# Second message-passing layer: stage lags shortened on the Pool and Vector engines, with the group-sum matmuls and the `side` and `acc` updates moved

A Trainium2 kernel in raw Bass, reviewed for correctness before it was run.

## The reference

~~~python
import numpy as np
import jax
import jax.numpy as jnp
def _softmax(x, axis=-1):
    return jax.nn.softmax(x, axis=axis)
def _gelu(x):
    return jax.nn.gelu(x, approximate=True)
def _silu(x):
    return jax.nn.silu(x)
def _sigmoid(x):
    return jax.nn.sigmoid(x)
def _layernorm(x, axis=-1, eps=1e-05):
    m = jnp.mean(x, axis=axis, keepdims=True)
    v = jnp.var(x, axis=axis, keepdims=True)
    return (x - m) / jnp.sqrt(v + eps)
def _scatter_add(tgt, idx, src, axis=0):
    return tgt.at[idx].add(src)
def _segment_sum(src, seg, n):
    return jax.ops.segment_sum(src, seg, n)
kernel_name = 'mk_gnn_resnorm_d2_gnn_r8_65d094'
def setup_inputs(seed: int=0):
    np.random.seed(seed)
    _w = jnp.asarray
    def _rec_inputs():
        import jax
        import jax.numpy as jnp
        _gk = jax.random.key(seed)
        x = -0.0005121 + 1.001 * jax.random.normal(jax.random.fold_in(_gk, 1), (12500, 32), jnp.float32)
        src = jax.random.randint(jax.random.fold_in(_gk, 2), (400000,), 0, 12500, jnp.int32)
        dst = jnp.minimum((12500 * jax.random.uniform(jax.random.fold_in(_gk, 3), (400000,)) ** 2.0).astype(jnp.int32), 99999)
        _o = jnp.argsort(dst, stable=True)
        src = src[_o]
        dst = dst[_o]
        edge_attr_3 = 0.000844983 + 0.999762 * jax.random.normal(jax.random.fold_in(_gk, 11), (400000, 3), jnp.float32)
        edge_attr_4 = 0.000398945 + 1.00003 * jax.random.normal(jax.random.fold_in(_gk, 12), (400000, 4), jnp.float32)
        edge_weight = jax.random.uniform(jax.random.fold_in(_gk, 14), (400000,), jnp.float32, 0.0, 1)
        return (x, src, dst, edge_attr_3, edge_attr_4, edge_weight)
    x, src, dst, edge_attr_3, edge_attr_4, edge_weight = _rec_inputs()
    def _L0_gnn_setup():
        import jax, jax.numpy as jnp
        import numpy as np
        N_NODES = 12500
        N_EDGES = 200000
        IN_DIM = 32
        HID = 64
        OUT_DIM = 32
        EDGE_DIM = 4
        key = jax.random.key(seed)
        ks = jax.random.split(key, 12)
        x = jax.random.normal(ks[0], (N_NODES, IN_DIM), dtype=jnp.float32)
        edge_index = jax.random.randint(ks[1], (2, N_EDGES), 0, N_NODES, dtype=jnp.int32)
        edge_attr = jax.random.normal(ks[2], (N_EDGES, EDGE_DIM), dtype=jnp.float32)
        def lin(k, fan_in, fan_out):
            kw, kb = jax.random.split(k)
            bound = 1.0 / np.sqrt(fan_in)
            W = jax.random.uniform(kw, (fan_in, fan_out), minval=-bound, maxval=bound, dtype=jnp.float32)
            b = jax.random.uniform(kb, (fan_out,), minval=-bound, maxval=bound, dtype=jnp.float32)
            return (W, b)
        W1, b1 = lin(ks[3], 2 * IN_DIM, HID)
        W2, b2 = lin(ks[4], HID, 2 * HID)
        W3, b3 = lin(ks[5], 2 * HID, HID)
        W4, b4 = lin(ks[6], HID, OUT_DIM)
        return {'x': x, 'edge_index': edge_index, 'edge_attr': edge_attr, 'W1': W1, 'b1': b1, 'W2': W2, 'b2': b2, 'W3': W3, 'b3': b3, 'W4': W4, 'b4': b4}
    _L0_gnn_all = _L0_gnn_setup()
    _L0_gnn_in = {k: v for k, v in _L0_gnn_all.items() if k in ('W1', 'b1', 'W2', 'b2', 'W3', 'b3', 'W4', 'b4')}
    del _L0_gnn_all
    def _L1_gnn_setup():
        import jax, jax.numpy as jnp
        import numpy as np
        from math import factorial, pi, sqrt
        MUL = 8
        RS = [(MUL, 0), (MUL, 1)]
        N_NODES = 2500
        N_EDGES = 80000
        FEAT_DIM = sum((m * (2 * l + 1) for m, l in RS))
        R_DIM = sum((mo * mi * (2 * min(lo, li) + 1) for mo, lo in RS for mi, li in RS))
        HIDDEN = 64
        def _cg(j1, j2, j3, m1, m2, m3):
            if m1 + m2 != m3:
                return 0.0
            f = factorial
            pre = sqrt((2 * j3 + 1) * f(j3 + j1 - j2) * f(j3 - j1 + j2) * f(j1 + j2 - j3) / f(j1 + j2 + j3 + 1))
            pre *= sqrt(f(j3 + m3) * f(j3 - m3) * f(j1 - m1) * f(j1 + m1) * f(j2 - m2) * f(j2 + m2))
            kmin = max(0, j2 - j3 - m1, j1 - j3 + m2)
            kmax = min(j1 + j2 - j3, j1 - m1, j2 + m2)
            s = 0.0
            for k in range(kmin, kmax + 1):
                s += (-1) ** k / (f(k) * f(j1 + j2 - j3 - k) * f(j1 - m1 - k) * f(j2 + m2 - k) * f(j3 - j2 + m1 + k) * f(j3 - j1 - m2 + k))
            return pre * s
        def _w3j_complex(l1, l2, l3):
            w = np.zeros((2 * l1 + 1, 2 * l2 + 1, 2 * l3 + 1))
            for m1 in range(-l1, l1 + 1):
                for m2 in range(-l2, l2 + 1):
                    m3 = -(m1 + m2)
                    if abs(m3) <= l3:
                        w[m1 + l1, m2 + l2, m3 + l3] = (-1) ** (l1 - l2 - m3) / sqrt(2 * l3 + 1) * _cg(l1, l2, l3, m1, m2, -m3)
            return w
        def _A(l):
            A = np.zeros((2 * l + 1, 2 * l + 1), dtype=complex)
            A[l, l] = 1.0
            for m in range(1, l + 1):
                A[l + m, l + m] = (-1) ** m / sqrt(2)
                A[l + m, l - m] = 1.0 / sqrt(2)
                A[l - m, l - m] = 1j / sqrt(2)
                A[l - m, l + m] = -1j * (-1) ** m / sqrt(2)
            return A
        def real_w3j(l1, l2, l3):
            wc = _w3j_complex(l1, l2, l3).astype(complex)
            wr = np.einsum('abc,ma,nb,oc->mno', wc, _A(l1).conj(), _A(l2).conj(), _A(l3).conj())
            i = int(np.argmax(np.abs(wr)))
            ph = wr.flat[i] / abs(wr.flat[i])
            wr = wr / ph
            assert np.abs(wr.imag).max() < 1e-10
            return np.real(wr).astype(np.float32)
        _W3J = {}
        for _mo, _lo in RS:
            for _mi, _li in RS:
                for _lf in range(abs(_lo - _li), _lo + _li + 1):
                    if (_lo, _lf, _li) not in _W3J:
                        _W3J[_lo, _lf, _li] = jnp.asarray(real_w3j(_lo, _lf, _li))
        _NORM = []
        for _mo, _lo in RS:
            _num = sum((mi * (2 * min(_lo, li) + 1) for mi, li in RS))
            _NORM.append(sqrt(4.0 * pi) * sqrt(2.0 * _lo + 1.0) / sqrt(_num))
        _F_OFFS = [0] + list(np.cumsum([mi * (2 * li + 1) for mi, li in RS]))
        def spherical_harmonics(rel_vec):
            r = rel_vec / jnp.linalg.norm(rel_vec, axis=-1, keepdims=True)
            x, y, z = (r[:, 0], r[:, 1], r[:, 2])
            y0 = jnp.full_like(x, 0.5 / sqrt(pi))[:, None]
            c1 = sqrt(3.0 / (4.0 * pi))
            y1 = c1 * jnp.stack([y, z, x], axis=-1)
            c2a = 0.5 * sqrt(15.0 / pi)
            c2b = 0.25 * sqrt(5.0 / pi)
            c2c = 0.25 * sqrt(15.0 / pi)
            y2 = jnp.stack([c2a * x * y, c2a * y * z, c2b * (3.0 * z * z - 1.0), c2a * x * z, c2c * (x * x - y * y)], axis=-1)
            return jnp.concatenate([y0, y1, y2], axis=-1)
        key = jax.random.key(seed)
        ks = jax.random.split(key, 6)
        features = jax.random.normal(ks[0], (N_NODES, FEAT_DIM), dtype=jnp.float32)
        abs_distances = jax.random.uniform(ks[1], (N_EDGES,), dtype=jnp.float32, minval=0.1, maxval=1.0)
        rel_vec = jax.random.normal(ks[2], (N_EDGES, 3), dtype=jnp.float32)
        edge_index = jax.random.randint(ks[3], (2, N_EDGES), 0, N_NODES, dtype=jnp.int32)
        w1 = jax.random.normal(ks[4], (1, HIDDEN), dtype=jnp.float32)
        b1 = jnp.zeros((HIDDEN,), jnp.float32)
        w2 = jax.random.normal(ks[5], (HIDDEN, R_DIM), dtype=jnp.float32) / sqrt(HIDDEN)
        b2 = jnp.zeros((R_DIM,), jnp.float32)
        return {'features': features, 'abs_distances': abs_distances, 'rel_vec': rel_vec, 'edge_index': edge_index, 'w1': w1, 'b1': b1, 'w2': w2, 'b2': b2}
    _L1_gnn_all = _L1_gnn_setup()
    _L1_gnn_in = {k: v for k, v in _L1_gnn_all.items() if k in ('w1', 'b1', 'w2', 'b2')}
    del _L1_gnn_all
    return {'x': x, 'src': src, 'dst': dst, 'edge_attr_3': edge_attr_3, 'edge_attr_4': edge_attr_4, 'edge_weight': edge_weight, 'L0_gnn_W1': _L0_gnn_in['W1'], 'L0_gnn_b1': _L0_gnn_in['b1'], 'L0_gnn_W2': _L0_gnn_in['W2'], 'L0_gnn_b2': _L0_gnn_in['b2'], 'L0_gnn_W3': _L0_gnn_in['W3'], 'L0_gnn_b3': _L0_gnn_in['b3'], 'L0_gnn_W4': _L0_gnn_in['W4'], 'L0_gnn_b4': _L0_gnn_in['b4'], 'L1_gnn_w1': _L1_gnn_in['w1'], 'L1_gnn_b1': _L1_gnn_in['b1'], 'L1_gnn_w2': _L1_gnn_in['w2'], 'L1_gnn_b2': _L1_gnn_in['b2']}
def reference(x, src, dst, edge_attr_3, edge_attr_4, edge_weight, L0_gnn_W1, L0_gnn_b1, L0_gnn_W2, L0_gnn_b2, L0_gnn_W3, L0_gnn_b3, L0_gnn_W4, L0_gnn_b4, L1_gnn_w1, L1_gnn_b1, L1_gnn_w2, L1_gnn_b2):
    import jax
    import jax.numpy as jnp
    def _L0_gnn_ref(x, edge_index, edge_attr, W1, b1, W2, b2, W3, b3, W4, b4):
        import jax, jax.numpy as jnp
        import numpy as np
        N_NODES = 12500
        N_EDGES = 200000
        IN_DIM = 32
        HID = 64
        OUT_DIM = 32
        EDGE_DIM = 4
        j_idx = edge_index[0]
        i_idx = edge_index[1]
        x_j = x[j_idx]
        x_i = x[i_idx]
        msg = jnp.concatenate([x_i, x_j - x_i], axis=-1)
        h = jax.nn.relu(msg @ W1 + b1)
        h = jax.nn.relu(h @ W2 + b2)
        h = jax.nn.relu(h @ W3 + b3)
        m = h @ W4 + b4
        s = jax.ops.segment_sum(m, i_idx, num_segments=N_NODES)
        cnt = jax.ops.segment_sum(jnp.ones((m.shape[0],), m.dtype), i_idx, num_segments=N_NODES)
        return s / jnp.maximum(cnt, 1.0)[:, None]
    def _L1_gnn_ref(features, abs_distances, rel_vec, edge_index, w1, b1, w2, b2):
        import jax, jax.numpy as jnp
        import numpy as np
        from math import factorial, pi, sqrt
        MUL = 8
        RS = [(MUL, 0), (MUL, 1)]
        N_NODES = 2500
        N_EDGES = 80000
        FEAT_DIM = sum((m * (2 * l + 1) for m, l in RS))
        R_DIM = sum((mo * mi * (2 * min(lo, li) + 1) for mo, lo in RS for mi, li in RS))
        HIDDEN = 64
        def _cg(j1, j2, j3, m1, m2, m3):
            if m1 + m2 != m3:
                return 0.0
            f = factorial
            pre = sqrt((2 * j3 + 1) * f(j3 + j1 - j2) * f(j3 - j1 + j2) * f(j1 + j2 - j3) / f(j1 + j2 + j3 + 1))
            pre *= sqrt(f(j3 + m3) * f(j3 - m3) * f(j1 - m1) * f(j1 + m1) * f(j2 - m2) * f(j2 + m2))
            kmin = max(0, j2 - j3 - m1, j1 - j3 + m2)
            kmax = min(j1 + j2 - j3, j1 - m1, j2 + m2)
            s = 0.0
            for k in range(kmin, kmax + 1):
                s += (-1) ** k / (f(k) * f(j1 + j2 - j3 - k) * f(j1 - m1 - k) * f(j2 + m2 - k) * f(j3 - j2 + m1 + k) * f(j3 - j1 - m2 + k))
            return pre * s
        def _w3j_complex(l1, l2, l3):
            w = np.zeros((2 * l1 + 1, 2 * l2 + 1, 2 * l3 + 1))
            for m1 in range(-l1, l1 + 1):
                for m2 in range(-l2, l2 + 1):
                    m3 = -(m1 + m2)
                    if abs(m3) <= l3:
                        w[m1 + l1, m2 + l2, m3 + l3] = (-1) ** (l1 - l2 - m3) / sqrt(2 * l3 + 1) * _cg(l1, l2, l3, m1, m2, -m3)
            return w
        def _A(l):
            A = np.zeros((2 * l + 1, 2 * l + 1), dtype=complex)
            A[l, l] = 1.0
            for m in range(1, l + 1):
                A[l + m, l + m] = (-1) ** m / sqrt(2)
                A[l + m, l - m] = 1.0 / sqrt(2)
                A[l - m, l - m] = 1j / sqrt(2)
                A[l - m, l + m] = -1j * (-1) ** m / sqrt(2)
            return A
        def real_w3j(l1, l2, l3):
            wc = _w3j_complex(l1, l2, l3).astype(complex)
            wr = np.einsum('abc,ma,nb,oc->mno', wc, _A(l1).conj(), _A(l2).conj(), _A(l3).conj())
            i = int(np.argmax(np.abs(wr)))
            ph = wr.flat[i] / abs(wr.flat[i])
            wr = wr / ph
            assert np.abs(wr.imag).max() < 1e-10
            return np.real(wr).astype(np.float32)
        _W3J = {}
        for _mo, _lo in RS:
            for _mi, _li in RS:
                for _lf in range(abs(_lo - _li), _lo + _li + 1):
                    if (_lo, _lf, _li) not in _W3J:
                        _W3J[_lo, _lf, _li] = jnp.asarray(real_w3j(_lo, _lf, _li))
        _NORM = []
        for _mo, _lo in RS:
            _num = sum((mi * (2 * min(_lo, li) + 1) for mi, li in RS))
            _NORM.append(sqrt(4.0 * pi) * sqrt(2.0 * _lo + 1.0) / sqrt(_num))
        _F_OFFS = [0] + list(np.cumsum([mi * (2 * li + 1) for mi, li in RS]))
        def spherical_harmonics(rel_vec):
            r = rel_vec / jnp.linalg.norm(rel_vec, axis=-1, keepdims=True)
            x, y, z = (r[:, 0], r[:, 1], r[:, 2])
            y0 = jnp.full_like(x, 0.5 / sqrt(pi))[:, None]
            c1 = sqrt(3.0 / (4.0 * pi))
            y1 = c1 * jnp.stack([y, z, x], axis=-1)
            c2a = 0.5 * sqrt(15.0 / pi)
            c2b = 0.25 * sqrt(5.0 / pi)
            c2c = 0.25 * sqrt(15.0 / pi)
            y2 = jnp.stack([c2a * x * y, c2a * y * z, c2b * (3.0 * z * z - 1.0), c2a * x * z, c2c * (x * x - y * y)], axis=-1)
            return jnp.concatenate([y0, y1, y2], axis=-1)
        src, dst = (edge_index[0], edge_index[1])
        R = jax.nn.relu(abs_distances[:, None] @ w1 + b1) @ w2 + b2
        Y = spherical_harmonics(rel_vec)
        Fj = features[src]
        E = Fj.shape[0]
        msg_blocks = []
        r_off = 0
        for i, (mo, lo) in enumerate(RS):
            acc = jnp.zeros((E, mo, 2 * lo + 1), dtype=features.dtype)
            for j, (mi, li) in enumerate(RS):
                n_lf = 2 * min(lo, li) + 1
                sz = mo * mi * n_lf
                Rb = R[:, r_off:r_off + sz].reshape(E, mo, mi, n_lf)
                r_off += sz
                Fb = Fj[:, _F_OFFS[j]:_F_OFFS[j + 1]].reshape(E, mi, 2 * li + 1)
                for k, lf in enumerate(range(abs(lo - li), lo + li + 1)):
                    C = _W3J[lo, lf, li]
                    Yf = Y[:, lf * lf:(lf + 1) * (lf + 1)]
                    acc = acc + _NORM[i] * jnp.einsum('euv,ef,evi,ofi->euo', Rb[..., k], Yf, Fb, C)
            msg_blocks.append(acc.reshape(E, -1))
        msg = jnp.concatenate(msg_blocks, axis=-1)
        out = jnp.zeros((features.shape[0], msg.shape[1]), dtype=features.dtype)
        out = out.at[dst].add(msg)
        return out
    edge_index = jnp.stack([src, dst])
    x = _layernorm(x + _L0_gnn_ref(x, edge_index, edge_attr_4, L0_gnn_W1, L0_gnn_b1, L0_gnn_W2, L0_gnn_b2, L0_gnn_W3, L0_gnn_b3, L0_gnn_W4, L0_gnn_b4), axis=-1)
    x = _layernorm(x + _L1_gnn_ref(x, edge_weight, edge_attr_3, edge_index, L1_gnn_w1, L1_gnn_b1, L1_gnn_w2, L1_gnn_b2), axis=-1)
    return x
_drawn_inputs = setup_inputs
def setup_inputs(seed=0):
    import zlib
    import numpy as np
    out = dict(_drawn_inputs(seed))
    spreads = {'L1_gnn_b1': (0.0, 0.1), 'L1_gnn_b2': (0.0, 0.1)}
    factors = {'L0_gnn_W1': 2.773, 'L0_gnn_b1': 8.0}
    for name, (base, spread) in spreads.items():
        noise = np.random.default_rng([zlib.crc32(name.encode()), seed]).standard_normal(out[name].shape)
        drawn = base * np.exp(spread * noise) if base else spread * noise
        out[name] = jnp.asarray(drawn.astype(out[name].dtype))
    for name, factor in factors.items():
        out[name] = (out[name] * factor).astype(out[name].dtype)
    return out
~~~

## The kernel before

This version passed the check below.

Parts that the change does not touch are left out, as marked.

~~~python
import concourse.bass as bass
from concourse import mybir
from contextlib import ExitStack
from math import factorial, pi, sqrt
FP32 = mybir.dt.float32
I32 = mybir.dt.int32
U32 = mybir.dt.uint32
ALU = mybir.AluOpType
ACT = mybir.ActivationFunctionType
AX = mybir.AxisListType
NODES, EDGES = 12500, 400000
D, H, H2 = 32, 64, 128
MUL, RH = 8, 64
P = 128
TILES = EDGES // P
GT = 5
GE = GT * P
GROUPS = TILES // GT
W = 64
U = 5
BLOCKS = GROUPS // U
NQ, NC = 125, 100
RQ = TILES // NQ
GQ = GROUPS // NQ
PADN = NODES + W
SPLIT = 3
ROWS = 24
CH = (40 - ROWS) * 16 // P
TILE_LAG = 3
EPS = 1e-5
# ... lines 31 to 42 left out
def spread(ap, axis, n):
# ... lines 44 to 46 left out
    return ap.broadcast_to(shape)
def turns(eng, lag):
    peeled = 2 if lag else 1
    for b in range(peeled):
# ... lines 51 to 57 left out
def live(b, k, lag):
    return not isinstance(b, int) or 0 <= b * U + k - lag < GROUPS
def slot(k, lag):
    return (k - lag) % U
def wait_groups(eng, sem, sweep, count, per_group=1):
    if not isinstance(count, int) or count > 0:
        eng.wait_ge(sem, (sweep * GROUPS + count) * per_group)
def wait_slot(eng, sem, sweep, b, k, lag, dmas=1):
    rounds = b + (k - lag) // U + 1
    if not isinstance(rounds, int) or rounds > 0:
        eng.wait_ge(sem[slot(k, lag)], (sweep * BLOCKS + rounds) * (16 * dmas))
def build(nc, t, out):
    ctx = ExitStack()
    with ctx:
        def sb(c, name, shape, dt=FP32):
            return c.enter_context(nc.sbuf_tensor(name, shape, dt))
        def pb(c, name):
            return c.enter_context(nc.psum_tensor(name, [128, 512], FP32))
        def sem(name):
            return ctx.enter_context(nc.semaphore(name))
        a_table = nc.dram_tensor("a_table", [PADN, H], FP32, kind="Internal").ap()
        b_table = nc.dram_tensor("b_table", [NODES, H], FP32, kind="Internal").ap()
        x1_table = nc.dram_tensor("x1_table", [NODES, D], FP32, kind="Internal").ap()
        base_dram = nc.dram_tensor("base_dram", [1, GROUPS], FP32, kind="Internal").ap()
        span_dram = nc.dram_tensor("span_dram", [1, NQ], FP32, kind="Internal").ap()
# ... lines 83 to 117 left out
        with setup:
# ... lines 119 to 157 left out
            with nc.Block() as block:
                @block.sync
                def _(sp):
# ... lines 161 to 185 left out
                    sp.wait_ge(ab_copied, NB4)
                    sp.dma_start(a_table[0:NODES, :].rearrange("(q c) h -> q (c h)", q=NQ), ab[:, 0, :]).then_inc(tables_out, 16)
                    sp.dma_start(b_table.rearrange("(q c) h -> q (c h)", q=NQ), ab[:, 1, :]).then_inc(tables_out, 16)
                    sp.dma_start(a_table[NODES:PADN, :], zero[:, :]).then_inc(tables_out, 16)
                    sp.wait_ge(tables_out, 48)
                @block.gpsimd
                def _(pool):
                    nc.gpsimd.memset(ident[:, :], 0.0).then_inc(setup_ids, 1)
                    nc.gpsimd.memset(sum16[:, :, :], 1.0).then_inc(sum16_step, 1)
                    nc.gpsimd.iota(iota_i[:, :], pattern=[[1, W]], base=0, channel_multiplier=0).then_inc(setup_ids, 1)
                    nc.gpsimd.iota(iotc_i[:, :], pattern=[[0, 1]], base=0, channel_multiplier=1).then_inc(setup_ids, 1)
                    pool.wait_ge(setup_ids, 3)
                    nc.gpsimd.affine_select(out=ident[:, :], in_=ident[:, :], compare_op=ALU.not_equal, fill=1.0,
                                            base=0, pattern=[[-1, P]], channel_multiplier=1).then_inc(setup_ids, 1)
                    pool.wait_ge(sum16_step, 1)
                    nc.gpsimd.affine_select(out=sum16[:, :, :], in_=sum16[:, :, :], compare_op=ALU.is_ge, fill=0.0,
                                            base=16 * (ROWS - MUL), pattern=[[P, CH], [-16, D]], channel_multiplier=1).then_inc(sum16_step, 1)
                    pool.wait_ge(sum16_step, 2)
                    nc.gpsimd.affine_select(out=sum16[:, :, :], in_=sum16[:, :, :], compare_op=ALU.is_ge, fill=0.0,
                                            base=15 - 16 * (ROWS - MUL), pattern=[[-P, CH], [16, D]], channel_multiplier=-1).then_inc(sum16_step, 1)
                @block.scalar
                def _(act):
# ... lines 208 to 282 left out
                def _(pe):
# ... lines 284 to 286 left out
                    def columns(b):
# ... lines 288 to 290 left out
                        for j in range(4):
                            last = nc.tensor.matmul(ps[2 + b % 2][0:NQ, j * 2 * H:(j + 1) * 2 * H],
                                                    x_t[:, b % 2, j * NQ:(j + 1) * NQ], w1_ab[:, :], start=True, stop=True)
                        last.then_inc(ab_made, 1)
                    for b in range(NB4):
                        if b >= 2:
                            pe.wait_ge(xt_copied, b - 1)
                        for j in range(4):
                            c = 4 * b + j
                            last = nc.tensor.transpose(ps[b % 2][0:D, j * NQ:(j + 1) * NQ],
                                                       x_nodes[:, c * D:(c + 1) * D], ident[0:NQ, 0:NQ])
                        last.then_inc(xt_made, 1)
                        if b >= 1:
                            columns(b - 1)
# ... lines 305 to 308 left out
                    for b in range(2 * 7):
# ... lines 310 to 312 left out
                        for j in range(min(4, RQ - 4 * (b % 7))):
                            k = 4 * (b % 7) + j
                            last = nc.tensor.transpose(ps[b % 2][:, j * NQ:(j + 1) * NQ], rows[:, k * P:(k + 1) * P],
                                                       ident[0:NQ, 0:NQ])
                        last.then_inc(idx_tr, 1)
        acc = sb(ctx, "acc", [H + 1, PADN])
        gathers_begun = sem("gathers_begun")
        def move_windows(dve, swept):
            nc.vector.tensor_scalar(dst_rel[:, :], dst_rel[:, :], float(-W), None, ALU.add)
            nc.vector.tensor_scalar(base_col[:, :], base_col[:, :], float(W), None, ALU.add)
            nc.vector.tensor_scalar(base_i[:, :], base_i[:, :], W, NODES, ALU.add, ALU.min).then_inc(swept, 1)
        l0 = ExitStack()
        with l0:
# ... lines 326 to 356 left out
            with nc.Block() as block:
                @block.sync
                def _(sp):
                    dst_rows = t["dst"].unsqueeze(0)
                    sweeps = sp.value_load(sweeps_i[0:1, 0:1], min_val=1, max_val=256)
                    with sp.Fori(0, sweeps) as s:
                        sp.wait_ge(swept, s + 1)
                        for b, k in turns(sp, 0):
# ... lines 365 to 369 left out
                            base = sp.value_load(base_i[0:1, bass.ds(g, 1)], min_val=0, max_val=NODES)
                            sp.dma_start(a_win[:, k, :], a_table[bass.ds(base, W), :]).then_inc(a_win_in[k], 16)
                @block.gpsimd
                def _(pool):
                    sweeps = pool.value_load(sweeps_i[0:1, 0:1], min_val=1, max_val=256)
                    with pool.Fori(0, sweeps) as s:
                        pool.wait_ge(swept, s + 1)
                        for b, k in turns(pool, 0):
                            g = b * U + k
                            wait_groups(pool, idx_ready, s, g + 1)
                            wait_groups(pool, h1_made, s, g - U + 1)
                            pool.sem_inc(gathers_begun, 1)
                            for j in range(GT):
# ... lines 383 to 387 left out
                def _(act):
                    sweeps = act.value_load(sweeps_i[0:1, 0:1], min_val=1, max_val=256)
                    with act.Fori(0, sweeps) as s:
                        act.wait_ge(swept, s + 1)
                        for b, k in turns(act, 4):
                            g = b * U + k
                            if live(b, k, 0):
                                wait_slot(act, b_rows_in, s, b - 1, k, 0, GT)
                                nc.scalar.activation(idx[:, k, :], src_f[:, bass.ds(g * GT, GT)], ACT.Copy).then_inc(idx_ready, 1)
                            if live(b, k, 2):
                                z = slot(k, 2)
                                wait_groups(act, h1_made, s, g - 2 + 1)
                                wait_groups(act, h2_made, s, g - 2 - U + 1)
                                for (lo, hi), ps in zip(halves, ps_h1):
                                    last = nc.scalar.activation(h1[:, z, lo * P:hi * P], ps[0:H, 0:(hi - lo) * P], ACT.Relu)
                                last.then_inc(h1_relu, 1)
                            if live(b, k, 3):
                                z = slot(k, 3)
                                wait_groups(act, h2_made, s, g - 3 + 1)
                                wait_groups(act, h3_made, s, g - 3 - U + 1)
                                for (lo, hi), ps in zip(halves, ps_h2):
                                    last = nc.scalar.activation(h2[:, z, lo * P:hi * P], ps[:, 0:(hi - lo) * P], ACT.Relu,
                                                                bias=b2_col[:, :])
                                last.then_inc(h2_relu, 1)
                            if live(b, k, 4):
                                z = slot(k, 4)
                                wait_groups(act, h3_biased, s, g - 4 + 1)
                                wait_groups(act, sum_made, s, g - 4 - U + 1)
                                nc.scalar.activation(h3[:, z, :, 0:H], h3_raw[:, z, :].rearrange("p (j h) -> p j h", j=GT),
                                                     ACT.Relu).then_inc(h3_relu, 1)
                @block.tensor
                def _(pe):
                    sweeps = pe.value_load(sweeps_i[0:1, 0:1], min_val=1, max_val=256)
                    with pe.Fori(0, sweeps) as s:
                        pe.wait_ge(swept, s + 1)
                        for b, k in turns(pe, 3):
                            g = b * U + k
                            if live(b, k, 0):
# ... lines 426 to 429 left out
                                for (lo, hi), ps in zip(halves, ps_h1):
# ... lines 431 to 433 left out
                                    last = nc.tensor.matmul(ps[0:H, 0:(hi - lo) * P], a_win[:, k, :], pick_t[:, k, lo * P:hi * P],
                                                            start=False, stop=True)
                                last.then_inc(h1_made, 1)
                            if live(b, k, 1):
                                z = slot(k, 1)
                                wait_groups(pe, h1_relu, s, g - 1 + 1)
                                wait_groups(pe, h2_relu, s, g - 1)
                                for (lo, hi), ps in zip(halves, ps_h2):
                                    last = nc.tensor.matmul(ps[:, 0:(hi - lo) * P], w2_sb[:, :], h1[:, z, lo * P:hi * P],
                                                            start=True, stop=True)
                                last.then_inc(h2_made, 1)
                            if live(b, k, 2):
                                z = slot(k, 2)
                                wait_groups(pe, h2_relu, s, g - 2 + 1)
                                wait_groups(pe, h3_biased, s, g - 2)
                                for j in range(GT):
                                    last = nc.tensor.matmul(ps_h3[:, j * H:(j + 1) * H], h2[:, z, j * P:(j + 1) * P], w3_sb[:, :],
                                                            start=True, stop=True)
                                last.then_inc(h3_made, 1)
                            if live(b, k, 3):
                                z = slot(k, 3)
                                wait_groups(pe, h3_relu, s, g - 3 + 1)
                                wait_groups(pe, pick_made, s, g - 3 + 1)
                                wait_groups(pe, sum_added, s, g - 3)
                                if isinstance(b, int) and b == 0:
                                    pe.wait_ge(cleared, 2)
                                for j in range(GT):
                                    last = nc.tensor.matmul(ps_sum[0:H + 1, 0:W], h3[:, z, j, :], pick[:, z, j, :],
                                                            start=(j == 0), stop=(j == GT - 1))
                                last.then_inc(sum_made, 1)
                @block.vector
                def _(dve):
# ... lines 466 to 470 left out
                    with dve.Fori(0, sweeps) as s:
                        dve.wait_ge(swept, s + 1)
                        for b, k in turns(dve, 4):
                            g = b * U + k
                            if live(b, k, 0):
                                wait_slot(dve, dst_t_in, s, b, k, 0)
                                wait_groups(dve, h1_made, s, g - U + 1)
                                nc.vector.tensor_scalar(pick_t[:, k, :], dst_t[:, k, :], base_col[:, bass.ds(g, 1)], None,
                                                        ALU.is_equal).then_inc(pick_t_made, 1)
                                wait_groups(dve, sum_made, s, g - U + 1)
                                nc.vector.tensor_tensor(pick[:, k], spread(dst_rel[:, bass.ds(g * GT, GT)], 2, W),
                                                        spread(iota_row[:, :], 1, GT), ALU.is_equal).then_inc(pick_made, 1)
                            if live(b, k, 3):
# ... lines 484 to 486 left out
                                nc.vector.tensor_tensor(h3_raw[:, z, :].rearrange("p (j h) -> p j h", j=GT),
                                                        ps_h3[:, 0:GT * H].rearrange("p (j h) -> p j h", j=GT),
                                                        spread(b3_bc[:, :], 1, GT), ALU.add).then_inc(h3_biased, 1)
                            if live(b, k, 4):
                                base = dve.value_load(base_i[0:1, bass.ds(g - 4, 1)], min_val=0, max_val=NODES)
                                wait_groups(dve, sum_made, s, g - 4 + 1)
                                wait_groups(dve, sum_added, s, g - 4)
                                nc.vector.tensor_tensor(acc[:, bass.ds(base, W)], acc[:, bass.ds(base, W)],
                                                        ps_sum[0:H + 1, 0:W], ALU.add).then_inc(sum_added, 1)
                        wait_groups(dve, sum_added, s, GROUPS)
                        move_windows(dve, swept)
        def node_step(last):
            step = ExitStack()
            n_out = D if last else D + 1
            tag = "1" if last else "0"
            chunks = [(c, min(15, NC - c)) for c in range(0, NC, 15)]
            with step:
# ... lines 504 to 513 left out
                with nc.Block() as block:
# ... lines 515 to 534 left out
                    def _(dve):
# ... lines 536 to 550 left out
                        link(nc.vector.tensor_tensor(sq[:, :, :], yd, yd, ALU.mult))
                        nc.vector.tensor_reduce(stat[:, 1, :], sq[:, :, :], AX.X, ALU.add).then_inc(spread_made, 1)
                        dve.wait_ge(root_made, 1)
                        link(nc.vector.reciprocal(stat[:, 3, :], stat[:, 2, :]))
# ... lines 555 to 564 left out
        with prep:
# ... lines 566 to 577 left out
            with nc.Block() as block:
# ... lines 579 to 583 left out
                def _(pe):
                    pe.wait_ge(attr_in, 16)
                    for m, (n, c, k0, kn) in enumerate(turns_n):
                        if m >= 2:
                            pe.wait_ge(axis_copied, m - 1)
                        for k in range(k0, k0 + kn):
                            last = nc.tensor.transpose(ps[m % 2][:, (k - k0) * NQ:(k - k0 + 1) * NQ], attr_rows[:, k, :, c],
                                                       ident[0:NQ, 0:NQ])
                        last.then_inc(axis_turned, 1)
                @block.scalar
                def _(act):
# ... lines 595 to 597 left out
                def _(dve):
# ... lines 599 to 609 left out
                    link(nc.vector.tensor_tensor(part[:, :], unit[:, 2, :], unit[:, 2, :], ALU.mult))
                    nc.vector.tensor_tensor(norm[:, :], norm[:, :], part[:, :], ALU.add).then_inc(squares_made, 1)
                    dve.wait_ge(norm_made, 1)
                    link(nc.vector.reciprocal(norm[:, :], norm[:, :]))
                    link(nc.vector.tensor_tensor(unit[:, :, :], unit[:, :, :], spread(norm[:, :], 1, 3), ALU.mult))
        l1 = ExitStack()
        with l1:
# ... lines 617 to 634 left out
            ps_sum = pb(l1, "ps_sum1")
            np_place = [ps_np[i][:, 0:CH * W] for i in (0, 1, 0, 1, 2)]
            weight_in = [sem(f"weight_in{u}") for u in range(U)]
            f_rows_in = [sem(f"f_rows_in{u}") for u in range(U)]
# ... lines 639 to 649 left out
            vec_made = sem("vec_made")
            summed = sem("summed")
            along_made = sem("along_made")
            out0_copied = sem("out0_copied")
            side_made = sem("side_made")
            np_made = sem("np_made")
            np_copied = sem("np_copied")
            sum_made = sem("sum_made1")
            sum_added = sem("sum_added1")
            swept = sem("swept1")
            def wait_tile(eng, sem, sweep, g, j):
                if not isinstance(g, int) or g >= 0:
                    eng.wait_ge(sem, (sweep * GROUPS + g) * GT + (j + 1))
            def wait_sums(eng, sweep, g, half):
                if not isinstance(g, int) or g >= 0:
                    eng.wait_ge(summed, (sweep * GROUPS + g) * 2 + (half + 1))
            with nc.Block() as block:
                @block.sync
                def _(sp):
                    weights = t["edge_weight"].unsqueeze(0)
                    sweeps = sp.value_load(sweeps_i[0:1, 0:1], min_val=1, max_val=256)
                    with sp.Fori(0, sweeps) as s:
                        sp.wait_ge(swept, s + 1)
                        for b, k in turns(sp, 0):
                            g = b * U + k
                            wait_tile(sp, r_made, s, g - U, GT - 1)
                            sp.dma_start(hid[0:RH + 1, k, :], weights[:, bass.ds(g * GE, GE)].broadcast_to([RH + 1, GE]))\
                                .then_inc(weight_in[k], 16)
                @block.gpsimd
                def _(pool):
                    sweeps = pool.value_load(sweeps_i[0:1, 0:1], min_val=1, max_val=256)
                    with pool.Fori(0, sweeps) as s:
                        pool.wait_ge(swept, s + 1)
                        for b, k in turns(pool, 5):
                            g = b * U + k
                            if live(b, k, 3):
                                z = slot(k, 3)
                                wait_groups(pool, n5_made, s, g - 3 + 1)
                                wait_groups(pool, f_copied, s, g - 3 + 1)
                                wait_tile(pool, r_used, s, g - 3 - U, GT - 1)
                                wait_groups(pool, vec_made, s, g - 3)
                                nc.gpsimd.tensor_tensor(cross[:, 0], f5[:, z, :, 2:5, :], spread(n5[:, z, :, 1:4], 3, MUL), ALU.mult)
                                nc.gpsimd.tensor_tensor(cross[:, 1], f5[:, z, :, 1:4, :], spread(n5[:, z, :, 2:5], 3, MUL), ALU.mult)\
                                    .then_inc(cross_made, 1)
                                wait_groups(pool, cross_made, s, g - 3 + 1)
                                nc.gpsimd.tensor_tensor(vec_in[:, z, :, :, 1, :], cross[:, 0], cross[:, 1], ALU.subtract).then_inc(vec_made, 1)
                            if live(b, k, 0):
                                wait_groups(pool, idx_ready, s, g + 1)
                                wait_groups(pool, f_copied, s, g - U + 1)
                                pool.sem_inc(gathers_begun, 1)
                            for j in range(GT if live(b, k, 0) else 0):
                                nc.gpsimd.indirect_dma_start(
                                    out=f_rows[:, k, j, :], out_offset=None, in_=x1_table,
                                    in_offset=bass.IndirectOffsetOnAxis(ap=idx[:, k, j:j + 1], axis=0),
                                ).then_inc(f_rows_in[k], 16)
                            if live(b, k, 5):
                                z = slot(k, 5)
                                wait_groups(pool, summed, s, g - 5 + 1, 2)
                                wait_groups(pool, sum_made, s, g - 5 - U + 1)
                                nc.gpsimd.tensor_tensor(side[:, z, :, MUL:D].rearrange("p j (u o) -> p j u o", o=3),
                                                        spread(sums[:, z, :, 0:MUL], 3, 3), spread(n5[:, z, :, 0:3], 2, MUL),
                                                        ALU.mult).then_inc(along_made, 1)
                @block.scalar
                def _(act):
                    sweeps = act.value_load(sweeps_i[0:1, 0:1], min_val=1, max_val=256)
                    with act.Fori(0, sweeps) as s:
                        act.wait_ge(swept, s + 1)
                        for b, k in turns(act, 5):
                            g = b * U + k
                            if live(b, k, 0):
                                wait_slot(act, f_rows_in, s, b - 1, k, 0, GT)
                                nc.scalar.activation(idx[:, k, :], src_f[:, bass.ds(g * GT, GT)], ACT.Copy).then_inc(idx_ready, 1)
                            if live(b, k, 1):
                                z = slot(k, 1)
                                wait_groups(act, along_made, s, g - 1 - U + 1)
                                nv = unit[:, :, bass.ds(g * GT - GT, GT)].rearrange("p o j -> p j o")
                                nc.scalar.copy(n5[:, z, :, 0:3], nv)
                                nc.scalar.copy(n5[:, z, :, 3:5], nv[:, :, 0:2]).then_inc(n5_made, 1)
                            if live(b, k, 2):
                                z = slot(k, 2)
                                wait_slot(act, f_rows_in, s, b, k, 2, GT)
                                wait_tile(act, r_used, s, g - 2 - U, GT - 1)
                                f1 = f_rows[:, z, :, MUL:D].rearrange("p j (v o) -> p j o v", v=MUL)
                                nc.scalar.copy(mix_in[:, z, :, 0, :], f_rows[:, z, :, 0:MUL])
                                nc.scalar.copy(f5[:, z, :, 0:3, :], f1)
                                nc.scalar.copy(f5[:, z, :, 3:5, :], f1[:, :, 0:2, :])
                                nc.scalar.copy(vec_in[:, z, :, :, 0, :], f1).then_inc(f_copied, 1)
                                wait_slot(act, weight_in, s, b, k, 2)
                                nc.scalar.activation(hid[0:RH + 1, z, :], hid[0:RH + 1, z, :], ACT.Relu, bias=r_b1[:, :], scale=r_w1[:, :])\
                                    .then_inc(hid_made, 1)
                            if live(b, k, 3):
                                z = slot(k, 3)
                                wait_groups(act, picked, s, g - 3)
                                for j in range(GT):
                                    mm = nc.scalar.activation(gap2[:, j, :], iota_row[:, :], ACT.Square, scale=-1.0,
                                                              bias=dst_rel[:, bass.ds(g * GT + (j - 3 * GT), 1)])
                                mm.then_inc(gap2_made, 1)
                                wait_groups(act, sum_made, s, g - 3 - U + 1)
                                wait_groups(act, gap2_made, s, g - 3 + 1)
                                nc.scalar.activation(pick[:, z], gap2[:, :, :], ACT.Relu, scale=-1.0, bias=one_col[:, :])\
                                    .then_inc(picked, 1)
                            if live(b, k, 5):
                                z = slot(k, 5)
                                wait_tile(act, np_made, s, g - 5, GT - 1)
                                wait_groups(act, sum_made, s, g - 5 - U + 1)
                                nc.scalar.copy(node_prods[:, z].rearrange("p c w -> p (c w)"), np_place[z]).then_inc(np_copied, 1)
                                wait_groups(act, summed, s, g - 5 + 1, 2)
                                nc.scalar.copy(side[:, z, :, 0:MUL], sums[:, z, :, MUL:2 * MUL]).then_inc(out0_copied, 1)
                @block.tensor
                def _(pe):
                    sweeps = pe.value_load(sweeps_i[0:1, 0:1], min_val=1, max_val=256)
                    def sum_products(s, b, k, lag, j):
                        z = slot(k, lag)
                        g = b * U + k - lag
                        wait_tile(pe, r_used, s, g, j)
                        if j == 0:
                            wait_groups(pe, picked, s, g + 1)
                            wait_groups(pe, np_copied, s, g - 1)
                        for c in range(CH):
                            mm = nc.tensor.matmul(np_place[z][:, c * W:(c + 1) * W], prods[:, j, 16 * ROWS + c * P:16 * ROWS + (c + 1) * P],
                                                  pick[:, z, j, :], start=(j == 0 and c == 0),
                                                  stop=(j == GT - 1 and c == CH - 1))
                        mm.then_inc(np_made, 1)
                    with pe.Fori(0, sweeps) as s:
                        pe.wait_ge(swept, s + 1)
                        for b, k in turns(pe, 3):
                            g = b * U + k
                            if live(b, k, 0):
                                wait_groups(pe, hid_made, s, g + 1)
                            for j in range(GT):
                                if live(b, k, 0):
                                    back, before = r_before[j]
                                    wait_tile(pe, r_used, s, g + back, before)
                                    nc.tensor.matmul(ps_r[j][:, 0:384], hid[:, k, j * P:(j + 1) * P], r_w2[:, :],
                                                     start=True, stop=True).then_inc(r_made, 1)
                                behind = 1 if j < TILE_LAG else 0
                                if live(b, k, behind):
                                    sum_products(s, b, k, behind, (j - TILE_LAG) % GT)
                            if live(b, k, 3):
                                z = slot(k, 3)
                                wait_groups(pe, np_copied, s, g - 3 + 1)
                                wait_groups(pe, side_made, s, g - 3 + 1)
                                wait_groups(pe, out0_copied, s, g - 3 + 1)
                                wait_groups(pe, sum_added, s, g - 3)
                                for c in range(CH):
                                    nc.tensor.matmul(ps_sum[0:D, 0:W], sum16[:, c, :], node_prods[:, z, c, :],
                                                     start=(c == 0), stop=False)
                                for j in range(GT):
                                    last = nc.tensor.matmul(ps_sum[0:D, 0:W], side[:, z, j, :], pick[:, z, j, :],
                                                            start=False, stop=(j == GT - 1))
                                last.then_inc(sum_made, 1)
                @block.vector
                def _(dve):
                    nc.vector.memset(hid[RH:P, :, :], 0.0).then_inc(swept, 1)
                    sweeps = dve.value_load(sweeps_i[0:1, 0:1], min_val=1, max_val=256)
                    with dve.Fori(0, sweeps) as s:
                        dve.wait_ge(swept, s + 1)
                        for b, k in turns(dve, 5):
                            g = b * U + k
                            def products(j):
                                if not live(b, k, 1):
                                    return
                                z = slot(k, 1)
                                if j == 0:
                                    wait_groups(dve, mix_made, s, g - 1 + 1)
                                    wait_groups(dve, vec_made, s, g - 1 + 1)
                                    wait_groups(dve, sum_made, s, g - 1 - U + 1)
                                wait_sums(dve, s, g - 2, 0 if j < 3 else 1)
                                wait_tile(dve, r_made, s, g - 1, j)
                                wait_tile(dve, np_made, s, g - 2, j)
                                nc.vector.tensor_tensor(
                                    prods[:, j, 0:256].rearrange("p (r s) -> p r s", s=16),
                                    ps_r[j][:, 0:256].rearrange("p (r s) -> p r s", s=16),
                                    spread(mix_in[:, z, j].rearrange("p s v -> p (s v)"), 1, 16), ALU.mult)
                                nc.vector.tensor_tensor(
                                    prods[:, j, 256:640].rearrange("p (u o s) -> p u o s", u=MUL, o=3),
                                    spread(ps_r[j][:, 256:384].rearrange("p (u s) -> p u s", u=MUL), 2, 3),
                                    spread(vec_in[:, z, j].rearrange("p o t v -> p o (t v)"), 1, MUL), ALU.mult)\
                                    .then_inc(r_used, 1)
                            def sum_rows(lag, half):
                                if not live(b, k, lag):
                                    return
                                z = slot(k, lag)
                                lo, hi = ((0, 3), (3, GT))[half]
                                wait_tile(dve, r_used, s, g - lag, hi - 1)
                                nc.vector.tensor_reduce(sums[:, z, lo:hi, :],
                                                        prods[:, lo:hi, 0:16 * ROWS].rearrange("p j (r s) -> p j r s", s=16),
                                                        AX.X, ALU.add).then_inc(summed, 1)
                            products(0)
                            sum_rows(2, 1)
                            products(1)
                            if live(b, k, 0):
                                wait_groups(dve, n5_made, s, g + 1)
                                wait_groups(dve, f_copied, s, g + 1)
                                nc.vector.tensor_tensor(dots[:, :, :, :], f5[:, k, :, 0:3, :].rearrange("p j o v -> p j v o"),
                                                        spread(n5[:, k, :, 0:3], 2, MUL), ALU.mult).then_inc(dots_made, 1)
                            products(2)
                            products(3)
                            sum_rows(1, 0)
                            if live(b, k, 0):
                                wait_groups(dve, dots_made, s, g + 1)
                                nc.vector.tensor_reduce(mix_in[:, k, :, 1, :], dots[:, :, :, :], AX.X, ALU.add).then_inc(mix_made, 1)
                            products(4)
                            if live(b, k, 4):
                                z = slot(k, 4)
                                wait_groups(dve, along_made, s, g - 4 + 1)
                                more = side[:, z, :, MUL:ROWS - MUL]
                                nc.vector.tensor_tensor(more, more, sums[:, z, :, 2 * MUL:ROWS], ALU.add).then_inc(side_made, 1)
                            if live(b, k, 5):
                                base = dve.value_load(base_i[0:1, bass.ds(g - 5, 1)], min_val=0, max_val=NODES)
                                wait_groups(dve, sum_made, s, g - 5 + 1)
                                wait_groups(dve, sum_added, s, g - 5)
                                nc.vector.tensor_tensor(acc[0:D, bass.ds(base, W)], acc[0:D, bass.ds(base, W)],
                                                        ps_sum[0:D, 0:W], ALU.add).then_inc(sum_added, 1)
                        wait_groups(dve, sum_added, s, GROUPS)
                        move_windows(dve, swept)
        node_step(True)
_INS = ["x", "src", "dst", "edge_attr_3", "edge_weight", "L0_gnn_W1", "L0_gnn_b1", "L0_gnn_W2", "L0_gnn_b2",
        "L0_gnn_W3", "L0_gnn_b3", "L0_gnn_W4", "L0_gnn_b4", "L1_gnn_w1", "L1_gnn_b1", "L1_gnn_w2", "L1_gnn_b2"]
def kernel(**inputs):
    import numpy as _np
    import concourse.bacc as _bacc
    from concourse import mybir as _mybir
    from concourse.bass_utils import run_bass_kernel_spmd as _run
    nc = _bacc.Bacc("TRN2", target_bir_lowering=False, num_devices=1)
    arrays, tensors = {}, {}
    for name in _INS:
        a = _np.ascontiguousarray(inputs[name])
        arrays[f"in_{name}_dram"] = a
        tensors[name] = nc.dram_tensor(f"in_{name}_dram", a.shape, _mybir.dt.from_np(a.dtype), kind="ExternalInput").ap()
    out = nc.dram_tensor("out_dram", (NODES, D), FP32, kind="ExternalOutput").ap()
    build(nc, tensors, out)
    r = _run(nc, [arrays], core_ids=[0])
    return r.results[0]["out_dram"]
~~~

## The change

The change shortens the software pipeline of the second graph layer. The Pool product into `side` moves from lag 5 to lag 4. The Vector addition into `side` moves from lag 4 to lag 3 and runs right after the late half of `sum_rows`. The Tensor engine issues the lag-3 group sum after its second tile of the turn instead of at the end, so that Vector can fold `ps_sum` into `acc` at the end of the same turn (lag 3 instead of 5). Slots, semaphores and arithmetic keep their form.

~~~diff
--- before.py
+++ after.py
@@ -679,9 +679,9 @@
                 def _(pool):
                     sweeps = pool.value_load(sweeps_i[0:1, 0:1], min_val=1, max_val=256)
                     with pool.Fori(0, sweeps) as s:
                         pool.wait_ge(swept, s + 1)
-                        for b, k in turns(pool, 5):
+                        for b, k in turns(pool, 4):
                             g = b * U + k
                             if live(b, k, 3):
                                 z = slot(k, 3)
                                 wait_groups(pool, n5_made, s, g - 3 + 1)
@@ -701,12 +701,12 @@
                                 nc.gpsimd.indirect_dma_start(
                                     out=f_rows[:, k, j, :], out_offset=None, in_=x1_table,
                                     in_offset=bass.IndirectOffsetOnAxis(ap=idx[:, k, j:j + 1], axis=0),
                                 ).then_inc(f_rows_in[k], 16)
-                            if live(b, k, 5):
-                                z = slot(k, 5)
-                                wait_groups(pool, summed, s, g - 5 + 1, 2)
-                                wait_groups(pool, sum_made, s, g - 5 - U + 1)
+                            if live(b, k, 4):
+                                z = slot(k, 4)
+                                wait_groups(pool, summed, s, g - 4 + 1, 2)
+                                wait_groups(pool, sum_made, s, g - 4 - U + 1)
                                 nc.gpsimd.tensor_tensor(side[:, z, :, MUL:D].rearrange("p j (u o) -> p j u o", o=3),
                                                         spread(sums[:, z, :, 0:MUL], 3, 3), spread(n5[:, z, :, 0:3], 2, MUL),
                                                         ALU.mult).then_inc(along_made, 1)
                 @block.scalar
@@ -784,28 +784,28 @@
                                                      start=True, stop=True).then_inc(r_made, 1)
                                 behind = 1 if j < TILE_LAG else 0
                                 if live(b, k, behind):
                                     sum_products(s, b, k, behind, (j - TILE_LAG) % GT)
-                            if live(b, k, 3):
-                                z = slot(k, 3)
-                                wait_groups(pe, np_copied, s, g - 3 + 1)
-                                wait_groups(pe, side_made, s, g - 3 + 1)
-                                wait_groups(pe, out0_copied, s, g - 3 + 1)
-                                wait_groups(pe, sum_added, s, g - 3)
-                                for c in range(CH):
-                                    nc.tensor.matmul(ps_sum[0:D, 0:W], sum16[:, c, :], node_prods[:, z, c, :],
-                                                     start=(c == 0), stop=False)
-                                for j in range(GT):
-                                    last = nc.tensor.matmul(ps_sum[0:D, 0:W], side[:, z, j, :], pick[:, z, j, :],
-                                                            start=False, stop=(j == GT - 1))
-                                last.then_inc(sum_made, 1)
+                                if j == 1 and live(b, k, 3):
+                                    z = slot(k, 3)
+                                    wait_groups(pe, np_copied, s, g - 3 + 1)
+                                    wait_groups(pe, side_made, s, g - 3 + 1)
+                                    wait_groups(pe, out0_copied, s, g - 3 + 1)
+                                    wait_groups(pe, sum_added, s, g - 3)
+                                    for c in range(CH):
+                                        nc.tensor.matmul(ps_sum[0:D, 0:W], sum16[:, c, :], node_prods[:, z, c, :],
+                                                         start=(c == 0), stop=False)
+                                    for i in range(GT):
+                                        last = nc.tensor.matmul(ps_sum[0:D, 0:W], side[:, z, i, :], pick[:, z, i, :],
+                                                                start=False, stop=(i == GT - 1))
+                                    last.then_inc(sum_made, 1)
                 @block.vector
                 def _(dve):
                     nc.vector.memset(hid[RH:P, :, :], 0.0).then_inc(swept, 1)
                     sweeps = dve.value_load(sweeps_i[0:1, 0:1], min_val=1, max_val=256)
                     with dve.Fori(0, sweeps) as s:
                         dve.wait_ge(swept, s + 1)
-                        for b, k in turns(dve, 5):
+                        for b, k in turns(dve, 3):
                             g = b * U + k
                             def products(j):
                                 if not live(b, k, 1):
                                     return
@@ -836,8 +836,13 @@
                                                         prods[:, lo:hi, 0:16 * ROWS].rearrange("p j (r s) -> p j r s", s=16),
                                                         AX.X, ALU.add).then_inc(summed, 1)
                             products(0)
                             sum_rows(2, 1)
+                            if live(b, k, 3):
+                                z = slot(k, 3)
+                                wait_groups(dve, along_made, s, g - 3 + 1)
+                                more = side[:, z, :, MUL:ROWS - MUL]
+                                nc.vector.tensor_tensor(more, more, sums[:, z, :, 2 * MUL:ROWS], ALU.add).then_inc(side_made, 1)
                             products(1)
                             if live(b, k, 0):
                                 wait_groups(dve, n5_made, s, g + 1)
                                 wait_groups(dve, f_copied, s, g + 1)
@@ -849,17 +854,12 @@
                             if live(b, k, 0):
                                 wait_groups(dve, dots_made, s, g + 1)
                                 nc.vector.tensor_reduce(mix_in[:, k, :, 1, :], dots[:, :, :, :], AX.X, ALU.add).then_inc(mix_made, 1)
                             products(4)
-                            if live(b, k, 4):
-                                z = slot(k, 4)
-                                wait_groups(dve, along_made, s, g - 4 + 1)
-                                more = side[:, z, :, MUL:ROWS - MUL]
-                                nc.vector.tensor_tensor(more, more, sums[:, z, :, 2 * MUL:ROWS], ALU.add).then_inc(side_made, 1)
-                            if live(b, k, 5):
-                                base = dve.value_load(base_i[0:1, bass.ds(g - 5, 1)], min_val=0, max_val=NODES)
-                                wait_groups(dve, sum_made, s, g - 5 + 1)
-                                wait_groups(dve, sum_added, s, g - 5)
+                            if live(b, k, 3):
+                                base = dve.value_load(base_i[0:1, bass.ds(g - 3, 1)], min_val=0, max_val=NODES)
+                                wait_groups(dve, sum_made, s, g - 3 + 1)
+                                wait_groups(dve, sum_added, s, g - 3)
                                 nc.vector.tensor_tensor(acc[0:D, bass.ds(base, W)], acc[0:D, bass.ds(base, W)],
                                                         ps_sum[0:D, 0:W], ALU.add).then_inc(sum_added, 1)
                         wait_groups(dve, sum_added, s, GROUPS)
                         move_windows(dve, swept)
~~~

## The check

The check is the build for the chip, then a run in the instruction-level simulator with its race detector on. The run must end, and the outputs must be finite and agree with the reference within bounds. The ways it can end:

A. it passes
B. a data race: two accesses to the same memory (SBUF, PSUM or DRAM) that nothing orders, a PSUM bank conflict among them
C. a semaphore race: a wait that different increments can meet, or an increment or clear that is not ordered with a wait and can change what the wait sees
D. deadlock or hang: instructions wait on each other for ever, whether the build finds the cycle, the simulator stops, or the run times out
E. NaN or inf turns up in an output or on the way
F. wrong values: finite, but they differ from the reference by more than the check allows
G. a read of memory that was never written or still holds another tile's data, or an access out of bounds
H. the build refuses the kernel: no space, an operand or instruction that the hardware rules do not allow, or a check of the builder such as low-precision accumulation
I. the chip stops the program with an error

## The review, before the run

T is an engine's turn number; group G sits in slot G mod 5. There are 625 groups and 125 blocks.

**Deadlock (greatest risk).** Vector turn T now ends by waiting for `sum_made` of group T-3, which Tensor produces inside its own turn T.
- Tensor reaches that point after r matmuls 0 and 1 of group T and np tiles 2 and 3 of group T-1.
- The np tiles need `r_used` (T-1, 2) and (T-1, 3). Vector signals these in turn T, before its final wait.
- `hid_made` T comes from the middle of Scalar turn T+2; `np_copied` and `out0_copied` T-3 come from its end.
- That end needs `np_made` T-3 (Tensor turn T-2) and `summed` T-3 (Vector turn T-1).
- `side_made` T-3 is signalled in Vector turn T before `products(1)`; `sum_added` T-4 ends Vector turn T-1.

Every edge points back.

The new `side` addition waits for `along_made` T-3, the end of Pool turn T+1. `products(0)` already waits for `vec_made` T-1, the start of Pool turn T+2, so nothing later is demanded. Pool turn T+1 needs `summed` T-3 from Vector turn T-1. In Pool's own frame, `along` for T-4 needs Vector turn T-2, whose `products(0)` needs the vec step at the start of that same Pool turn. No cycle.

**`r_before` (least trust; its lines are hidden).** Three `ps_np` banks and one `ps_sum` bank leave four for five r tiles, so two tiles share a bank. If tile 4 shares with tile 0, tile 0 waits for `r_used` (T-1, 4), which is in Vector turn T before its final wait. Tile 4 waits for (T, 0) in Vector turn T+1, and the sum has already been issued at `j == 1`. Only tiles 0 and 1 sharing a bank would lock, a pairing with the least slack.

**Fill and drain.** Last group 624:
- Vector `sum_rows(2, 1)` at turn 626, `side` and `acc` at 627, the last turn of `turns(dve, 3)`.
- Pool `along` at 628, the last of `turns(pool, 4)`.
- Tensor sum at 627, with its j loop still running and r matmuls dead.
- Scalar copies at 629.

Group 0 starts at Vector and Tensor turn 3 and Pool turn 4. Each semaphore that `wait_groups` counts still gets one increment per group (`summed` two).

**Buffer reuse.**
- `side`: Pool waits for `sum_made` G-5 with `g - 4 - U + 1`; the Vector addition waits for `along_made`; Tensor waits for `side_made` and `out0_copied`. Scalar's columns 0:8 are disjoint.
- `sums`: the Vector read is covered because Pool waited for both `summed` counts before `along_made`. Overwriting by G+5 follows `products(0)` waiting for `sum_made` G.
- `n5`: Scalar still waits for `along_made` G-5, which follows `cross` on Pool and, through `summed`, Vector's `dots`.
- `pick`, `node_prods`: rewritten only after `sum_made` G-5. The earlier sum still follows every np tile of its group, since tile 4 of T-3 was issued in turn T-2.
- `prods`, `mix_in`, `vec_in`, `hid`, `f_rows`: guards untouched, and none relied on the longer lags.

**PSUM.** `ps_sum` is rewritten only after `sum_added` T-4 and read only after `sum_made` T-3. The sum now falls between np tiles 3 and 4 of T-1, but in another bank. The Trainium skill's PSUM page says a group's first matmul clears written bits only in its own bank, so the open np group survives.

**Sweep end.** `wait_groups(dve, sum_added, s, GROUPS)` still follows all upstream work before `move_windows`. Skipped early waits in the next sweep are covered by `swept`.

**Indices.** The inner loop uses `i`, so `j` is not clobbered. `z`, `base_i` and `acc` all use lag 3 consistently.

**Numerics.** Summation order within `ps_sum` and group order into `acc` are unchanged.

Chances: A 91%, B 3%, C 1%, D 3%, E 0.3%, F 0.7%, G 0.3%, H 0.4%, I 0.3%.

Forecast: A

## The result

The version passed the check.

## Which parts matter

Each of these was run through the same check:

- the change without its part at lines 705 to 708 (from `if live(b, k, 5):`) of the kernel before: deadlocked ("DeadlockException: Deadlock detected! / simulate(): machine quiescent with 6 timeline(s) still parked — deadlock: /   core 0 I-5420: parked on SemWait { wait: SyncWait { sync_type: semaphore, id: 190, ant_name: Some("side_made"), wait_mode: sem_ge_reg, wait_value: None, wait_reg: Some("PE_tmp_5415") }, receive_overhead_ns: 12 }")
- the change without its part at lines 788 to 800 (from `if live(b, k, 3):`) of the kernel before: deadlocked ("DeadlockException: Deadlock detected! / simulate(): machine quiescent with 10 timeline(s) still parked — deadlock: /   core 0 I-3309: parked on SemWait { wait: SyncWait { sync_type: semaphore, id: 187, ant_name: Some("summed"), wait_mode: sem_ge_reg, wait_value: None, wait_reg: Some("Pool_tmp_3306") }, receive_overhead_ns: 35 }")
- the change without its part at lines 853 to 861 (from `if live(b, k, 4):`) of the kernel before: deadlocked ("DeadlockException: Deadlock detected! / simulate(): machine quiescent with 42 timeline(s) still parked — deadlock: /   core 0 I-3376: parked on SemWait { wait: SyncWait { sync_type: semaphore, id: 187, ant_name: Some("summed"), wait_mode: sem_ge_reg, wait_value: None, wait_reg: Some("Pool_tmp_3373") }, receive_overhead_ns: 35 }")

## Why

Below, T is an engine's turn and G a group. All counts come from the printed lags and loop order. Most of `turns` and all of `r_before` are in lines left out.

**The sum must come before Tensor's steps `j` 3 and 4.** In Tensor turn T, `sum_products(s, b, k, behind, (j - TILE_LAG) % GT)` takes tiles 2, 3, 4 of group T-1 at `j` 0, 1, 2, then tiles 0, 1 of group T at `j` 3, 4. Tile 0 of group T first waits `wait_tile(pe, r_used, s, g, j)`. Vector signals that in `products(0)` of its turn T+1.

Vector's turn T now ends with `wait_groups(dve, sum_made, s, g - 3 + 1)`. Through `sum_products`, a sum at `j == 1` stands behind tiles 2 and 3 of group T-1, which Vector signals earlier in that same turn.

The run that left the sum at the end of the turn shows the slip. From turn 3, Tensor's sum of group 0 would stand after `j == 3`, which waits for Vector turn 4. Vector turn 3 ends waiting for that sum. By then Vector has finished `summed` for groups 0 and 1 and only half of group 2. That fits the reported Pool wait on `summed`.

**The fold into `acc` must move with the sum.** The early sum waits `wait_groups(pe, sum_added, s, g - 3)`, so group T-4 must already be added. At lag 3 Vector adds it at the end of turn T-1.

With the old lag 5 kept, Vector adds it at the end of turn T+1. That turn's `products(2)` waits for `r_made` of tile 2 of group T, which Tensor issues at `j == 2`, behind the waiting sum. The first such pair is Tensor turn 4 with Vector turn 5. Vector has then finished `summed` through group 3 only, which again fits the Pool wait reported by that run. That run also kept the old lag-4 addition into `side` beside the new one; it takes no part in this cycle, but the run does not isolate the fold.

**Pool's lag must match its turn count.** Group 624 at lag 4 needs Pool turn 628, and at lag 5 turn 629. If `turns(pool, 4)` stops at 628, as `turns(dve, 3)` and the other loops suggest, the lag-5 body never signals `along_made` for group 624. Vector's addition then waits for it, and Tensor, at `wait_groups(pe, side_made, s, g - 3 + 1)`, waits for Vector. The run without that part did end with `side_made` as the printed wait. No cycle was found between the turns in the middle of the sweep, so the tail is the likely place, but the hidden `turns` leaves this an inference.

**The earlier `side` addition.** It stands after `sum_rows(2, 1)` and waits `wait_groups(dve, along_made, s, g - 3 + 1)`. Pool signalled that only after both `summed` counts of the group, so the wait also orders the addition after both reductions into `sums`. In Pool's order it asks for the end of turn T+1, while `products(0)` already asked for `vec_made` from the start of Pool turn T+2.

**Reuse.** `ps_sum` is overwritten only after `sum_added` of group T-4, and read after `sum_made`. It is a bank apart from the still open group in `np_place`. The Trainium skill's page "PSUM — Partial Sum Buffer" limits what a starting matmul clears to its own bank and quadrants. `side` and `pick` are rewritten only after `sum_made` of G-5, which now comes earlier than before.

**Not settled.** Whether `j == 0` or `j == 2` would also work was not run; for `j == 2` it also depends on the hidden `r_before`. Removal of the separate early `side` addition was not run. Nothing shown isolates `r_before`; the passing run shows that its waits deadlock at no `j`.

## On a chip

The pass does not show that the shorter lags save time on a chip, nor how the engines stall there; nothing shown speaks to that. The orderings traced above rest on semaphore waits in the code together with each engine's program order, not on the simulator's timing.

## The review in hindsight

The forecast was right. The deciding step was: "Vector signals these in turn T, before its final wait." It placed the new sum against Vector's own order and found every edge pointing back.

There is one real gap. The review put its least trust in the hidden `r_before` and wrote "Only tiles 0 and 1 sharing a bank would lock". It did not state the visible reason why the sum has to leave the end of the turn. At `j` 3 and 4 Tensor waits for `r_used` of group T itself, which belongs to Vector turn T+1. `(j - TILE_LAG) % GT` together with `behind` shows this, and the run without the moved sum deadlocked.

It also listed "`sum_added` T-4 ends Vector turn T-1" without saying that the old lag 5 would put it behind `products(2)`, the coupling that the third run hits. The tail count (Pool at 628, Vector at 627) was correct, and Vector's turn 627 is where the first of those runs most likely hung.

## What to carry to other kernels

When a stage lag is shortened in a pipeline of in-order engines, write down for each new wait the turn and the place within the turn at which its producer signals, then check that the producer does not first need something from after the wait. A stage that moves earlier can force its partner to move too: here the kernel deadlocked when the part that moves the sum was left out, and when the part that moves the fold into `acc` was left out. Check also that the number of drain turns still covers the largest lag in the loop body.
